# Finer-grained synchronisation in the kernel's tail: per-chunk residual, variance and last accumulator add, and one output store moved to the GpSimd queue

A Trainium2 kernel in raw Bass, reviewed for correctness before it was run.

## The reference

~~~python
import numpy as np
import jax
import jax.numpy as jnp
def _softmax(x, axis=-1):
    return jax.nn.softmax(x, axis=axis)
def _gelu(x):
    return jax.nn.gelu(x, approximate=True)
def _silu(x):
    return jax.nn.silu(x)
def _sigmoid(x):
    return jax.nn.sigmoid(x)
def _layernorm(x, axis=-1, eps=1e-05):
    m = jnp.mean(x, axis=axis, keepdims=True)
    v = jnp.var(x, axis=axis, keepdims=True)
    return (x - m) / jnp.sqrt(v + eps)
def _scatter_add(tgt, idx, src, axis=0):
    return tgt.at[idx].add(src)
def _segment_sum(src, seg, n):
    return jax.ops.segment_sum(src, seg, n)
kernel_name = 'mk_adj_resnorm_d1_adj_r2_68ea5c'
def setup_inputs(seed: int=0):
    np.random.seed(seed)
    _w = jnp.asarray
    def _rec_inputs():
        import jax
        import jax.numpy as jnp
        _gk = jax.random.key(seed)
        x = -0.0005207 + 1.001 * jax.random.normal(jax.random.fold_in(_gk, 1), (4096, 128), jnp.float32)
        _a = jax.random.bernoulli(jax.random.fold_in(_gk, 2), 0.000976562, (4096, 4096))
        _a = jnp.logical_or(_a, jnp.eye(4096, dtype=bool))
        _af = _a.astype(jnp.float32)
        adj = _af
        return (x, adj)
    x, adj = _rec_inputs()
    def _L0_gnn_setup():
        import jax, jax.numpy as jnp
        import numpy as np
        N = 4096
        D_IN = 128
        D_OUT = 128
        key = jax.random.key(seed)
        k_x, k_a, k_w, k_bias = jax.random.split(key, 4)
        x = jax.random.normal(k_x, (N, D_IN), dtype=jnp.float32)
        A_shape = jax.random.randint(k_a, (N, N), 0, 2).astype(jnp.float32)
        A_shape = A_shape.at[jnp.arange(N), jnp.arange(N)].set(1.0)
        lim = 1.0 / np.sqrt(D_IN)
        W = jax.random.uniform(k_w, (D_OUT, D_IN), jnp.float32, -lim, lim)
        bias = jax.random.uniform(k_bias, (D_OUT,), jnp.float32, -lim, lim)
        b = jnp.ones((1,), dtype=jnp.float32)
        return {'x': x, 'A_shape': A_shape, 'W': W, 'bias': bias, 'b': b}
    _L0_gnn_all = _L0_gnn_setup()
    _L0_gnn_in = {k: v for k, v in _L0_gnn_all.items() if k in ('W', 'bias', 'b')}
    del _L0_gnn_all
    return {'x': x, 'adj': adj, 'L0_gnn_W': _L0_gnn_in['W'], 'L0_gnn_bias': _L0_gnn_in['bias'], 'L0_gnn_b': _L0_gnn_in['b']}
def reference(x, adj, L0_gnn_W, L0_gnn_bias, L0_gnn_b):
    import jax
    import jax.numpy as jnp
    def _L0_gnn_ref(x, A_shape, W, bias, b):
        import jax, jax.numpy as jnp
        import numpy as np
        N = 4096
        D_IN = 128
        D_OUT = 128
        y = jnp.linalg.norm(x, axis=-1, keepdims=True)
        A = x @ x.T / (y @ y.T)
        A = A * b
        A = jnp.tanh(A / 8.0) * 8.0
        A = jnp.exp(A) * A_shape
        A = A / jnp.sum(A, axis=-1, keepdims=True)
        x = A @ x
        return x @ W.T + bias
    x = _layernorm(x + _L0_gnn_ref(x, adj, L0_gnn_W, L0_gnn_bias, L0_gnn_b), axis=-1)
    return x
_drawn_inputs = setup_inputs
def setup_inputs(seed=0):
    import zlib
    import numpy as np
    out = dict(_drawn_inputs(seed))
    spreads = {}
    factors = {}
    for name, (base, spread) in spreads.items():
        noise = np.random.default_rng([zlib.crc32(name.encode()), seed]).standard_normal(out[name].shape)
        drawn = base * np.exp(spread * noise) if base else spread * noise
        out[name] = jnp.asarray(drawn.astype(out[name].dtype))
    for name, factor in factors.items():
        out[name] = (out[name] * factor).astype(out[name].dtype)
    return out
~~~

## The kernel before

This version passed the check below.

~~~python
import concourse.bass as bass
from concourse import mybir
from contextlib import ExitStack
def adj_attention_layernorm(nc, x, adj, w, bias, b, out):
    fp32 = mybir.dt.float32
    fp16 = mybir.dt.float16
    ALU = mybir.AluOpType
    ACT = mybir.ActivationFunctionType
    AX = mybir.AxisListType
    N, D = x.shape
    P = 128
    Q = 32
    B = 512
    NB = N // B
    C = B // P
    NC = N // P
    F = D - 1
    SPLIT = 2.0 ** 12
    EPS = 1e-5
    WARM = 21
    NEAR = 3
    UNITS = 1 + NEAR
    FAR = NB // 2
    ABLK = 1 + 2 * NEAR
    RING = ABLK
    LOAD = 16 * (P // Q)
    ctx = ExitStack()
    with ctx:
        def sb(name, shape, dt=fp32):
            return ctx.enter_context(nc.sbuf_tensor(name, shape, dt))
        def pb(name, shape, dt=fp32):
            return ctx.enter_context(nc.psum_tensor(name, shape, dt))
        def sem(name):
            return ctx.enter_context(nc.semaphore(name))
        xrow = sb("xrow", [P, NC, D])
        xs = sb("xs", [P, NC, D])
        xhi = sb("xhi", [P, NC, P], fp16)
        xlo = sb("xlo", [P, NC, P], fp16)
        v = sb("v", [P, NC, D])
        acc = sb("acc", [P, N])
        raw = [sb(f"raw{s}", [P, B // Q, P]) for s in range(RING)]
        dT = [sb(f"dT{s}", [P, C, B]) for s in range(2)]
        xT = [sb(f"xT{s}", [P, C, B]) for s in range(2)]
        E = [sb(f"E{s}", [P, C, B]) for s in range(2)]
        vJ = [sb(f"vJ{s}", [P, C, D]) for s in range(2)]
        vI = sb("vI", [P, C, D])
        xsT = [sb(f"xsT{s}", [P, B]) for s in range(2)]
        ident = sb("ident", [P, P])
        restore = sb("restore", [P, D + 1])
        wrow = sb("wrow", [P, P])
        wcT = sb("wcT", [P, P])
        wsum = sb("wsum", [P, 1])
        wmean = sb("wmean", [P, 1])
        bcol = sb("bcol", [P, 1])
        scale = sb("scale", [P, 1])
        biasb = sb("biasb", [P, D])
        ssq = sb("ssq", [P, NC])
        root = sb("root", [P, NC])
        nrm = sb("nrm", [P, NC])
        quo = sb("quo", [P, NC])
        rn = sb("rn", [P, NC])
        vn = sb("vn", [P, NC])
        rs = sb("rs", [P, NC])
        var = sb("var", [P, NC])
        std = sb("std", [P, NC])
        rstd = sb("rstd", [P, NC])
        xmean = sb("xmean", [P, NC])
        epsc = sb("epsc", [P, 1])
        warm = sb("warm", [P, 3])
        y = xs
        squares = [t[:, :, :].rearrange("p c n -> p (c n)").rearrange("p (j c n) -> p j c n", c=C, n=D)
                   for t in (dT[0], dT[1])]
        junk = sb("junk", [P, C, D])
        S = pb("S", [P, C, B])
        ET = [pb(f"ET{s}", [P, B]) for s in range(2)]
        accD = pb("accD", [P, B])
        accX = pb("accX", [P, B])
        s_x = [sem(f"s_x{J}") for J in range(NB)]
        s_raw = [sem(f"s_raw{s}") for s in range(RING)]
        s_vJ = [sem(f"s_vJ{s}") for s in range(2)]
        s_out = sem("s_out")
        s_w = sem("s_w")
        s_b = sem("s_b")
        s_bias = sem("s_bias")
        s_const = sem("s_const")
        s_id = sem("s_id")
        s_sq = sem("s_sq")
        s_ssq = sem("s_ssq")
        s_root = sem("s_root")
        s_eps = sem("s_eps")
        s_warm = sem("s_warm")
        s_nrm = sem("s_nrm")
        s_xs = sem("s_xs")
        s_wT = sem("s_wT")
        s_wc = sem("s_wc")
        s_xT = sem("s_xT")
        s_hi = sem("s_hi")
        s_cpT = sem("s_cpT")
        s_loV = sem("s_loV")
        s_loP = sem("s_loP")
        s_z = sem("s_z")
        s_v = sem("s_v")
        s_S = sem("s_S")
        s_tanh = sem("s_tanh")
        s_E = sem("s_E")
        s_tr = sem("s_tr")
        s_ET = sem("s_ET")
        s_dmV = sem("s_dmV")
        s_dmP = sem("s_dmP")
        s_xm = sem("s_xm")
        s_dagg = sem("s_dagg")
        s_xagg = sem("s_xagg")
        s_addD = sem("s_addD")
        s_addX = sem("s_addX")
        s_vI = sem("s_vI")
        s_scale = sem("s_scale")
        s_xb = sem("s_xb")
        s_xmean = sem("s_xmean")
        s_xc = sem("s_xc")
        s_fT = sem("s_fT")
        s_rs = sem("s_rs")
        s_y = sem("s_y")
        s_ssy = sem("s_ssy")
        s_std = sem("s_std")
        s_rstd = sem("s_rstd")
        s_o = sem("s_o")
        s_o_end = sem("s_o_end")
        block = ctx.enter_context(nc.Block())
        def block_of(J):
            return slice(C * J, C * J + C)
        def bc(t, J, n):
            return t[:, block_of(J)].unsqueeze(2).to_broadcast([P, C, n])
        def pairs_of(t, first, last):
            return t[:, :].rearrange("p (h j c) -> p h j c", h=2, c=C)[:, :, first:last, :]
        ring_uses = [0] * RING
        far_raw = []
        for k in range(2 * FAR):
            ring_uses[(k - 1) % RING] += 1
            far_raw.append(((k - 1) % RING, LOAD * ring_uses[(k - 1) % RING], k))
        def far_unit(k):
            return dict(g=k, I=k, J=k + FAR, pair=True, pairs=k + 1, group=k, opens=True, closes=True, slot=k % 2,
                        raw=far_raw[2 * k:2 * k + 2], early=k < 2)
        def near_unit(I, u, J=None):
            first = 2 * u - 1 if u else 0
            return dict(g=FAR + UNITS * I + u, I=I, J=J if J is not None else (I + u) & (NB - 1) if u else I, pair=u > 0,
                        pairs=FAR + NEAR * I + u, group=FAR + I, opens=u == 0, closes=u == NEAR, slot=u % 2,
                        turn=UNITS // 2 * (I - 1) + u // 2 + u % 2,
                        raw=[(s, (I + ring_uses[s] + 1) * LOAD, 2 * FAR + ABLK * I + s)
                             for s in range(first, first + (2 if u else 1))],
                        new_I=u == 1, vI=I + 1, early=False)
        straight = [far_unit(k) for k in range(FAR)] + [near_unit(0, u) for u in range(UNITS)]
        last = [near_unit(NB - 1, u) for u in range(UNITS)]
        def place_of(t):
            return t["g"] if isinstance(t["g"], int) and t["g"] < FAR + UNITS else None
        def last_place_of(t):
            return t["g"] - last[0]["g"] if isinstance(t["g"], int) and t["g"] >= last[0]["g"] else None
        FINAL = [NEAR + u for u in range(UNITS)] + [0, 1, NB - 1, 2]
        EARLY = UNITS
        early_chunks = slice(C * FINAL[0], C * FINAL[EARLY - 1] + C)
        def final_of(n):
            half = 1 if n < EARLY else n % 2
            return S[:, 2 * half:2 * half + 2, 0:2 * (D + 2)].rearrange("p a (c n) -> p a c n", c=2)
        x_pairs = xrow[:, :, :].rearrange("p (h j c) d -> p h j c d", h=2, c=C)
        def projection_of(k, h):
            return S[:, 2 + h, :] if k else ET[h][:, :]
        def pair_squares(k):
            return squares[k // 2][:, 2 * (k % 2):2 * (k % 2) + 2]
        def run(engine, step):
            for k, t in enumerate(straight):
                step(t, straight[k - 1] if k >= 1 else None, straight[k - 2] if k >= 2 else None)
            J_regs = [engine.alloc_register(f"J{u}") for u in range(1, UNITS)]
            with engine.Fori(1, NB - 1) as I:
                p2, p1 = near_unit(I - 1, UNITS - 2), near_unit(I - 1, UNITS - 1)
                for u in range(UNITS):
                    J = I
                    if u:
                        engine.reg_alu(J_regs[u - 1], I, u, ALU.add)
                        engine.reg_alu(J_regs[u - 1], J_regs[u - 1], NB - 1, ALU.bitwise_and)
                        J = engine.snap(J_regs[u - 1], min_val=0, max_val=NB - 1)
                    t = near_unit(I, u, J)
                    step(t, p1, p2)
                    p2, p1 = p1, t
            line = [near_unit(NB - 2, UNITS - 2), near_unit(NB - 2, UNITS - 1)] + last
            for k in range(2, len(line)):
                step(line[k], line[k - 1], line[k - 2])
        @block.sync
        def _(sp):
            def load_x(k):
                for J in (k, k + FAR):
                    for q in range(P // Q):
                        src = x[J * B + P * q:J * B + P * q + P, :].rearrange("(c r) d -> r c d", r=Q)
                        sp.dma_start(xrow[Q * q:Q * q + Q, block_of(J), :], src).then_inc(s_x[J], 16)
            sp.dma_start(wrow[:, :], w[:, :]).then_inc(s_w, 16)
            load_x(0)
            load_x(1)
            sp.dma_start(bcol[:, :], b.rearrange("(o n) -> o n", o=1).to_broadcast([P, 1])).then_inc(s_b, 16)
            def load(place, rows, cols):
                slot, _, before = place
                if not isinstance(before, int) or before >= RING:
                    sp.wait_ge(s_tr, before - RING + 1)
                for q in range(P // Q):
                    src = adj[bass.ds(rows * B, B), bass.ds(cols * B + P * q, P)]
                    sp.dma_start(raw[slot][Q * q:Q * q + Q, :, :], src.rearrange("(i r) n -> r i n", r=Q)) \
                        .then_inc(s_raw[slot], 16)
            def step(t, p1, p2):
                load(t["raw"][0], t["I"], t["J"])
                if t["pair"]:
                    load(t["raw"][1], t["J"], t["I"])
                if place_of(t) == 0:
                    sp.dma_start(biasb[:, :], bias.rearrange("(o n) -> o n", o=1).to_broadcast([P, D])) \
                        .then_inc(s_bias, 16)
                    for k in range(2, FAR):
                        load_x(k)
            run(sp, step)
            for n, J in enumerate(FINAL):
                if n < NB - 1:
                    sp.wait_ge(s_o, n + 1)
                else:
                    sp.wait_ge(s_o_end, 1)
                for q in range(P // Q):
                    dst = out[J * B + P * q:J * B + P * q + P, :].rearrange("(c r) d -> r c d", r=Q)
                    sp.dma_start(dst, y[Q * q:Q * q + Q, block_of(J), :]).then_inc(s_out, 16)
            sp.wait_ge(s_out, LOAD * NB)
        @block.gpsimd
        def _(pool):
            nc.gpsimd.memset(ident[:, :], 0.0).then_inc(s_id, 1)
            nc.gpsimd.memset(restore[:, :], 0.0).then_inc(s_id, 1)
            pool.wait_ge(s_id, 2)
            nc.gpsimd.affine_select(out=ident[:, :], in_=ident[:, :], compare_op=ALU.not_equal, fill=1.0, base=0,
                                    pattern=[[-1, P]], channel_multiplier=1).then_inc(s_id, 1)
            nc.gpsimd.affine_select(out=restore[:, 0:F], in_=restore[:, 0:F], compare_op=ALU.not_equal, fill=1.0,
                                    base=0, pattern=[[-1, F]], channel_multiplier=1).then_inc(s_id, 1)
            nc.gpsimd.memset(restore[:, F:D], -1.0).then_inc(s_id, 1)
            pool.wait_ge(s_id, 5)
            nc.gpsimd.affine_select(out=restore[:, F:D], in_=restore[:, F:D], compare_op=ALU.not_equal, fill=0.0,
                                    base=-F, pattern=[[0, 1]], channel_multiplier=1).then_inc(s_id, 1)
            nc.gpsimd.affine_select(out=restore[:, D:D + 1], in_=restore[:, D:D + 1], compare_op=ALU.not_equal,
                                    fill=1.0, base=-F, pattern=[[0, 1]], channel_multiplier=1).then_inc(s_id, 1)
            nc.gpsimd.memset(v[:, :, F:D], 1.0).then_inc(s_const, 1)
            nc.gpsimd.memset(acc[:, :], 0.0).then_inc(s_const, 1)
            def lower_part(k):
                pool.wait_ge(s_cpT, 2 * k + 2)
                rows = block_of(k + FAR)
                nc.gpsimd.tensor_tensor(xlo[:, rows, :].rearrange("p c n -> p (c n)"), xsT[1][:, :],
                                        xhi[:, rows, :].rearrange("p c n -> p (c n)"), ALU.subtract) \
                    .then_inc(s_loP, 1)
            def scaled(k):
                pool.wait_ge(s_nrm, 5 * min(k, 2) + 5)
                for J in (k, k + FAR):
                    nc.gpsimd.tensor_tensor(xs[:, block_of(J), :], xrow[:, block_of(J), :], bc(rn, J, D), ALU.mult) \
                        .then_inc(s_xs, 1)
            scaled(1)
            def step(t, p1, p2):
                if place_of(t) is not None and 1 <= place_of(t) < FAR - 1:
                    scaled(place_of(t) + 1)
                pool.wait_ge(s_tr, t["raw"][0][2] + 1)
                pool.wait_ge(s_E, t["g"] * 2 + 2)
                for c in range(C // 2, C):
                    nc.gpsimd.tensor_tensor(dT[t["slot"]][:, c, :], E[t["slot"]][:, c, :], dT[t["slot"]][:, c, :],
                                            ALU.mult).then_inc(s_dmP, 1)
                k = place_of(t)
                if k is not None and k < FAR:
                    if k + 1 < FAR:
                        lower_part(k + 1)
                    pool.wait_ge(s_xs, 2 * k + 2)
                    if k == 0:
                        pool.wait_ge(s_bias, 16)
                    for J in (k, k + FAR):
                        part = xrow[:, block_of(J), :]
                        nc.gpsimd.tensor_tensor(part, part, biasb[:, :].unsqueeze(1).to_broadcast([P, C, D]),
                                                ALU.add).then_inc(s_xb, 1)
                elif k is not None:
                    for n, J in enumerate((k - FAR, k)):
                        pool.wait_ge(s_xmean, 2 * (k - FAR) + n + 1)
                        part = xrow[:, block_of(J), :]
                        nc.gpsimd.tensor_tensor(part, part, bc(xmean, J, D), ALU.subtract).then_inc(s_xc, 1)
            run(pool, step)
            for n, J in enumerate(FINAL[:-1]):
                pool.wait_ge(s_rstd, 1 if n < EARLY else n - EARLY + 2)
                nc.gpsimd.tensor_tensor(y[:, block_of(J), :], y[:, block_of(J), :], bc(rstd, J, D), ALU.mult) \
                    .then_inc(s_o, 1)
        @block.scalar
        def _(act):
            act.wait_ge(s_eps, 1)
            def table_of(func, n):
                nc.scalar.activation(warm[:, n:n + 1], epsc[:, :], func).then_inc(s_warm, 1)
            table_of(ACT.Sqrt, 0)
            def squared(k):
                for J in (k, k + FAR):
                    act.wait_ge(s_x[J], LOAD)
                nc.scalar.activation(pair_squares(k), x_pairs[:, :, k], ACT.Square).then_inc(s_sq, 1)
            def rooted(first, last):
                act.wait_ge(s_ssq, 2 * min(last, 2) + max(last - 2, 0))
                nc.scalar.activation(pairs_of(root, first, last), pairs_of(ssq, first, last), ACT.Sqrt) \
                    .then_inc(s_root, 1)
            def squared_and_summed(k, h):
                J = k + FAR * h
                act.wait_ge(s_x[J], LOAD)
                for c in range(C):
                    m = C * J + c
                    done = nc.scalar.activation(pair_squares(k)[:, h, c], xrow[:, m, :], ACT.Square,
                                                accum_out=ssq[:, m:m + 1])
                done.then_inc(s_ssq, 1)
            squared_and_summed(0, 0)
            squared_and_summed(0, 1)
            rooted(0, 1)
            squared_and_summed(1, 0)
            def operands(k):
                for h in range(2):
                    act.wait_ge(s_xT, 2 * k + h + 1)
                    nc.scalar.activation(xhi[:, block_of(k + FAR * h), :].rearrange("p c n -> p (c n)"),
                                         S[:, h, :], ACT.Copy).then_inc(s_hi, 1)
                    if k >= 1 and h == 0:
                        act.wait_ge(s_z, 2 * k)
                        act.wait_ge(s_loV, k + 1)
                        if k >= 2:
                            act.wait_ge(s_loP, k - 1)
                    nc.scalar.activation(xsT[h][:, :], S[:, h, :], ACT.Copy).then_inc(s_cpT, 1)
            operands(0)
            squared_and_summed(1, 1)
            rooted(1, 2)
            act.wait_ge(s_b, 16)
            nc.scalar.activation(scale[:, :], bcol[:, :], ACT.Copy, scale=1.0 / (8.0 * SPLIT * SPLIT)) \
                .then_inc(s_scale, 1)
            table_of(ACT.Tanh, 1)
            act.wait_ge(s_scale, 1)
            def copy_v(dst, blk, s_done):
                act.dma_start(dst[:, :, :], v[:, bass.ds(blk * C, C), :]).then_inc(s_done, 16)
            def step(t, p1, p2):
                k = place_of(t)
                in_loop = not isinstance(t["g"], int)
                if k == FAR + NEAR - 1:
                    act.wait_ge(s_v, NB)
                    act.wait_ge(s_const, 1)
                    copy_v(vI, 0, s_vI)
                if in_loop and p1["new_I"]:
                    act.wait_ge(s_xagg, p1["pairs"] - 1)
                    copy_v(vI, p1["I"], s_vI)
                if in_loop or k == FAR + NEAR:
                    act.wait_ge(s_dagg, p2["g"] + 1)
                    copy_v(vJ[t["slot"]], t["J"], s_vJ[t["slot"]])
                for h in range(2):
                    half = S[:, 2 * h:2 * h + 2, :]
                    act.wait_ge(s_S, t["g"] * 2 + (h + 1))
                    nc.scalar.activation(half, half, ACT.Tanh, scale=scale[:, :]).then_inc(s_tanh, 1)
                    if h == 0 and not t["early"]:
                        act.wait_ge(s_dmV, p2["g"] * 2 + 2)
                        act.wait_ge(s_dmP, p2["g"] * 2 + 2)
                        act.wait_ge(s_ET, p2["pairs"] * C)
                    act.wait_ge(s_tanh, t["g"] * 2 + (h + 1))
                    nc.scalar.activation(E[t["slot"]][:, 2 * h:2 * h + 2, :], half, ACT.Exp, scale=8.0) \
                        .then_inc(s_E, 1)
                if k == 0:
                    squared(2)
                if k is not None and k + 1 < FAR:
                    operands(k + 1)
                if k == 0:
                    squared(3)
                    rooted(2, FAR)
                    table_of(ACT.Tanh, 2)
                if k is not None and k >= FAR:
                    for n, J in enumerate((k - FAR, k)):
                        before = 2 * (k - FAR) + n
                        act.wait_ge(s_xb, before + 1)
                        if before >= 1:
                            act.wait_ge(s_xmean, before)
                        for m in range(C * J, C * J + C):
                            done = nc.scalar.activation(junk[:, m % C, :], xrow[:, m, :], ACT.Copy, scale=1.0 / D,
                                                        accum_out=xmean[:, m:m + 1])
                        done.then_inc(s_xmean, 1)
                if last_place_of(t) is not None:
                    variance(last_place_of(t))
            def variance(n):
                if n == 0:
                    act.wait_ge(s_xmean, NB)
                else:
                    act.wait_ge(s_ssy, n)
                act.wait_ge(s_y, n + 1)
                for m in range(C * FINAL[n], C * FINAL[n] + C):
                    done = nc.scalar.activation(junk[:, m % C, :], y[:, m, :], ACT.Square, accum_out=var[:, m:m + 1])
                done.then_inc(s_ssy, 1)
            def deviation(n, chunks):
                act.wait_ge(s_ssy, n + 1)
                nc.scalar.activation(std[:, chunks], var[:, chunks], ACT.Sqrt, scale=1.0 / D, bias=epsc[:, :]) \
                    .then_inc(s_std, 1)
            run(act, step)
            deviation(EARLY - 1, early_chunks)
            for n in range(EARLY, NB):
                variance(n)
                deviation(n, block_of(FINAL[n]))
        @block.vector
        def _(dve):
            def summed(k):
                dve.wait_ge(s_sq, k - 1)
                nc.vector.tensor_reduce(pairs_of(ssq, k, k + 1)[:, :, 0], pair_squares(k), axis=AX.X, op=ALU.add) \
                    .then_inc(s_ssq, 1)
            def norms(first, last):
                part = lambda t: pairs_of(t, first, last)
                n = 5 * first
                dve.wait_ge(s_root, first + 1)
                nc.vector.reciprocal(part(quo), part(root)).then_inc(s_nrm, 1)
                dve.wait_ge(s_nrm, n + 1)
                nc.vector.tensor_tensor(part(quo), part(quo), part(ssq), ALU.mult).then_inc(s_nrm, 1)
                dve.wait_ge(s_nrm, n + 2)
                nc.vector.tensor_tensor(part(quo), part(quo), part(root), ALU.add).then_inc(s_nrm, 1)
                dve.wait_ge(s_nrm, n + 3)
                nc.vector.tensor_scalar(part(vn), part(quo), 0.5 / SPLIT, None, ALU.mult).then_inc(s_nrm, 1)
                dve.wait_ge(s_nrm, n + 4)
                nc.vector.reciprocal(part(rn), part(vn)).then_inc(s_nrm, 1)
            def lower_part(k, h=0):
                dve.wait_ge(s_cpT, 2 * k + h + 1)
                rows = block_of(k + FAR * h)
                nc.vector.tensor_tensor(xlo[:, rows, :].rearrange("p c n -> p (c n)"), xsT[h][:, :],
                                        xhi[:, rows, :].rearrange("p c n -> p (c n)"), ALU.subtract) \
                    .then_inc(s_loV, 1)
            def projected(k):
                for h in range(2):
                    J = k + FAR * h
                    dve.wait_ge(s_z, 2 * k + h + 1)
                    nc.vector.tensor_tensor(v[:, block_of(J), 0:F],
                                            projection_of(k, h).rearrange("p (c n) -> p c n", n=D)[:, :, 0:F],
                                            bc(vn, J, F), ALU.mult).then_inc(s_v, 1)
            nc.vector.memset(epsc[:, :], EPS).then_inc(s_eps, 1)
            dve.wait_ge(s_wT, 1)
            nc.vector.tensor_reduce(wsum[:, :], accD[:, 0:P], axis=AX.X, op=ALU.add).then_inc(s_wc, 1)
            dve.wait_ge(s_wc, 1)
            nc.vector.tensor_scalar(wmean[:, :], wsum[:, :], 1.0 / D, None, ALU.mult).then_inc(s_wc, 1)
            dve.wait_ge(s_wc, 2)
            nc.vector.tensor_scalar(wcT[:, :], accD[:, 0:P], wmean[:, 0:1], None, ALU.subtract).then_inc(s_wc, 1)
            norms(0, 1)
            dve.wait_ge(s_nrm, 5)
            for J in (0, FAR):
                nc.vector.tensor_tensor(xs[:, block_of(J), :], xrow[:, block_of(J), :], bc(rn, J, D), ALU.mult) \
                    .then_inc(s_xs, 1)
            lower_part(0)
            lower_part(0, 1)
            norms(1, 2)
            projected(0)
            dve.wait_ge(s_const, 2)
            def transposes(place, dst):
                slot, arrived, _ = place
                dve.wait_ge(s_raw[slot], arrived)
                nc.vector.transpose(dst[:, :, :].rearrange("p c (k q r) -> p c q k r", q=P // Q, r=Q),
                                    raw[slot][:, :, :].rearrange("p i (c r) -> p c i r", r=Q)).then_inc(s_tr, 1)
            def add(total, rows, done):
                part = acc[:, bass.ds(rows * B, B)]
                nc.vector.tensor_tensor(part, total[:, :], part, ALU.add).then_inc(done, 1)
            def add_d(p):
                dve.wait_ge(s_dagg, p["g"] + 1)
                dve.wait_ge(s_addX, p["pairs"] - 1)
                if not isinstance(p["group"], int) or p["group"] > 0:
                    dve.wait_ge(s_addD, p["group"])
                add(accD, p["I"], s_addD)
            def add_x(p):
                dve.wait_ge(s_xagg, p["pairs"])
                if not isinstance(p["pairs"], int) or p["pairs"] > 1:
                    dve.wait_ge(s_addX, p["pairs"] - 1)
                    dve.wait_ge(s_addD, p["group"])
                add(accX, p["J"], s_addX)
            def adds(p):
                if p["closes"]:
                    add_d(p)
                if p["pair"]:
                    add_x(p)
            def residual(n):
                J = FINAL[n]
                sums = final_of(n)[:, :, :, D]
                if n == 0:
                    dve.wait_ge(s_xc, NB)
                dve.wait_ge(s_fT, n + 1)
                nc.vector.reciprocal(rs[:, block_of(J)].rearrange("p (a c) -> p a c", a=2), sums).then_inc(s_rs, 1)
                dve.wait_ge(s_rs, n + 1)
                for c in range(C):
                    m = C * J + c
                    done = nc.vector.scalar_tensor_tensor(y[:, m, :], final_of(n)[:, c // 2, c % 2, 0:D],
                                                          rs[:, m:m + 1], xrow[:, m, :], ALU.mult, ALU.add)
                done.then_inc(s_y, 1)
            def reciprocal_of_std(count, chunks):
                dve.wait_ge(s_std, count)
                nc.vector.reciprocal(rstd[:, chunks], std[:, chunks]).then_inc(s_rstd, 1)
            def step(t, p1, p2):
                s = t["slot"]
                if place_of(t) == 1:
                    norms(2, FAR)
                if place_of(t) in (0, 1):
                    dve.wait_ge(s_ssq, 2 * t["g"] + 4)
                if not t["early"]:
                    dve.wait_ge(s_dagg, p2["g"] + 1)
                transposes(t["raw"][0], dT[s])
                if p2 is not None:
                    adds(p2)
                if t["pair"]:
                    if not t["early"]:
                        dve.wait_ge(s_xagg, p2["pairs"])
                    transposes(t["raw"][1], xT[s])
                dve.wait_ge(s_E, t["g"] * 2 + 1)
                dve.wait_ge(s_tr, t["raw"][-1][2] + 1)
                for c in range(C // 2):
                    nc.vector.tensor_tensor(dT[s][:, c, :], E[s][:, c, :], dT[s][:, c, :], ALU.mult) \
                        .then_inc(s_dmV, 1)
                k = place_of(t)
                n = last_place_of(t)
                if n == 0:
                    residual(n)
                if t["pair"]:
                    for c in range(C):
                        if c == 2 and k == 0:
                            summed(2)
                        if c == 2 and k is not None and k + 1 < FAR:
                            lower_part(k + 1)
                        if c == 2 and k == 0:
                            summed(3)
                        if c == 2 and k is not None and k + 1 < FAR:
                            projected(k + 1)
                        if c == 2 and n is not None:
                            residual(n)
                        dve.wait_ge(s_ET, (t["pairs"] - 1) * C + (c + 1))
                        nc.vector.tensor_tensor(xT[s][:, c, :], ET[c % 2][:, :], xT[s][:, c, :], ALU.mult) \
                            .then_inc(s_xm, 1)
            run(dve, step)
            adds(last[-2])
            reciprocal_of_std(1, early_chunks)
            residual(EARLY)
            residual(EARLY + 1)
            reciprocal_of_std(2, block_of(FINAL[EARLY]))
            add_d(last[-1])
            residual(EARLY + 2)
            reciprocal_of_std(3, block_of(FINAL[EARLY + 1]))
            add_x(last[-1])
            reciprocal_of_std(4, block_of(FINAL[EARLY + 2]))
            residual(EARLY + 3)
            end = block_of(FINAL[-1])
            reciprocal_of_std(5, end)
            dve.wait_ge(s_rstd, 5)
            nc.vector.tensor_tensor(y[:, end, :], y[:, end, :], bc(rstd, FINAL[-1], D), ALU.mult).then_inc(s_o_end, 1)
        @block.tensor
        def _(pe):
            pe.wait_ge(s_id, 7)
            pe.wait_ge(s_w, 16)
            nc.tensor.transpose(accD[:, 0:P], wrow[:, :], ident[:, :]).then_inc(s_wT, 1)
            for n in range(WARM):
                nc.tensor.matmul(accX[:, 0:P], ident[:, :], ident[:, :], start=n == 0, stop=n == WARM - 1)
            def transpose_x(k):
                if k >= 1:
                    pe.wait_ge(s_E, 2 * k)
                for h in range(2):
                    pe.wait_ge(s_xs, 2 * k + h + 1)
                    for c in range(C):
                        done = nc.tensor.transpose(S[:, h, P * c:P * c + P], xs[:, C * (k + FAR * h) + c, :],
                                                   ident[:, :])
                    done.then_inc(s_xT, 1)
            def project(k):
                if k == 0:
                    pe.wait_ge(s_wc, 3)
                for h in range(2):
                    pe.wait_ge(s_cpT, 2 * k + h + 1)
                    for c in range(C):
                        done = nc.tensor.matmul(projection_of(k, h)[:, P * c:P * c + P], xsT[h][:, P * c:P * c + P],
                                                wcT[:, :], start=True, stop=True)
                    done.then_inc(s_z, 1)
            transpose_x(0)
            project(0)
            def by_block(part):
                return part[:, :, :].rearrange("p (j c) n -> p j (c n)", c=C)
            def cosines(t):
                k = place_of(t)
                if k is not None and k < FAR:
                    pe.wait_ge(s_cpT, 2 * k + 2)
                    pe.wait_ge(s_loV, k + 2)
                    if k >= 1:
                        pe.wait_ge(s_loP, k)
                for c in range(C):
                    if k is not None and 1 <= k < FAR and c == 2:
                        pe.wait_ge(s_v, 2 * k + 2)
                    if last_place_of(t) is not None and last_place_of(t) >= 1 and c == 2:
                        pe.wait_ge(s_y, last_place_of(t))
                    if not (isinstance(t["g"], int) and t["g"] == 0) and c % 2 == 0:
                        pe.wait_ge(s_E, t["g"] * 2 - 1 + c // 2)
                    for n, (left, right) in enumerate(((xhi, xhi), (xhi, xlo), (xlo, xhi))):
                        done = nc.tensor.matmul(S[:, c, :], by_block(left)[:, t["J"], P * c:P * c + P],
                                                by_block(right)[:, t["I"], :],
                                                start=n == 0, stop=n == 2)
                    if c % 2:
                        done.then_inc(s_S, 1)
            def reads_v(p):
                return place_of(p) is not None or last_place_of(p) is not None
            def aggregate_d(p):
                direct = reads_v(p)
                if not direct:
                    pe.wait_ge(s_vJ[p["slot"]], (p["turn"] + 1) * 16)
                if p["opens"] and not (isinstance(p["group"], int) and p["group"] == 0):
                    pe.wait_ge(s_addD, p["group"])
                for c in range(C):
                    if c == 0:
                        pe.wait_ge(s_dmV, p["g"] * 2 + 2)
                    if c == C // 2:
                        pe.wait_ge(s_dmP, p["g"] * 2 + 2)
                    v_of_J = v[:, C * p["J"] + c, :] if direct else vJ[p["slot"]][:, c, :]
                    done = nc.tensor.matmul(accD[:, :], v_of_J, dT[p["slot"]][:, c, :],
                                            start=p["opens"] and c == 0, stop=p["closes"] and c == C - 1)
                done.then_inc(s_dagg, 1)
            def aggregate_x(p, h):
                direct = reads_v(p)
                if h == 0:
                    if not direct:
                        pe.wait_ge(s_vI, p["vI"] * 16)
                    if not isinstance(p["pairs"], int) or p["pairs"] > 1:
                        pe.wait_ge(s_addX, p["pairs"] - 1)
                    pe.wait_ge(s_xm, p["pairs"] * C)
                for c in range(2 * h, 2 * h + 2):
                    v_of_I = v[:, C * p["I"] + c, :] if direct else vI[:, c, :]
                    done = nc.tensor.matmul(accX[:, :], v_of_I, xT[p["slot"]][:, c, :],
                                            start=c == 0, stop=c == C - 1)
                if h == 1:
                    done.then_inc(s_xagg, 1)
            def transpose_E(t, h):
                pe.wait_ge(s_E, t["g"] * 2 + 2)
                if place_of(t) == 0:
                    pe.wait_ge(s_v, 2)
                    pe.wait_ge(s_const, 1)
                for k in range(2 * h, 2 * h + 2):
                    if k < 2:
                        if isinstance(t["pairs"], int) and t["pairs"] == 1:
                            pass
                        else:
                            pe.wait_ge(s_xm, (t["pairs"] - 1) * C - (1 - k))
                    else:
                        pe.wait_ge(s_xm, (t["pairs"] - 1) * C + (k - 1))
                    for c in range(C):
                        done = nc.tensor.transpose(ET[k % 2][:, P * c:P * c + P],
                                                   E[t["slot"]][:, c, P * k:P * k + P], ident[:, :])
                    done.then_inc(s_ET, 1)
            def finish(n):
                J = FINAL[n]
                if n < EARLY:
                    pe.wait_ge(s_E, last[n]["g"] * 2 + 2)
                    pe.wait_ge(s_addX, FAR + NEAR * J)
                    pe.wait_ge(s_addD, FAR + J + 1)
                elif n < NB - 2:
                    pe.wait_ge(s_addX, last[n - EARLY + 1]["pairs"])
                elif n == NB - 2:
                    pe.wait_ge(s_addD, last[-1]["group"] + 1)
                else:
                    pe.wait_ge(s_addX, last[-1]["pairs"])
                if n >= EARLY + 1:
                    pe.wait_ge(s_y, max(n - 1, EARLY))
                for c in range(C):
                    m = C * J + c
                    done = nc.tensor.matmul(final_of(n)[:, c // 2, c % 2, 0:D + 1], acc[:, P * m:P * m + P],
                                            restore[:, :], start=True, stop=True)
                done.then_inc(s_fT, 1)
            def step(t, p1, p2):
                cosines(t)
                if p1 is not None:
                    aggregate_d(p1)
                k = place_of(t)
                more = k is not None and k + 1 < FAR
                n = last_place_of(t)
                for h in range(2):
                    if more and h == 1:
                        project(k + 1)
                    if n == 0 and h == 1:
                        finish(n)
                    if t["pair"]:
                        transpose_E(t, h)
                    if n is not None and n >= 1 and h == 0:
                        finish(n)
                    if more and h == 0:
                        transpose_x(k + 1)
                    if p1 is not None and p1["pair"]:
                        aggregate_x(p1, h)
            run(pe, step)
            finish(EARLY)
            aggregate_d(last[-1])
            finish(EARLY + 1)
            aggregate_x(last[-1], 0)
            finish(EARLY + 2)
            aggregate_x(last[-1], 1)
            finish(EARLY + 3)
def kernel(x, adj, L0_gnn_W, L0_gnn_bias, L0_gnn_b):
    import numpy as np
    import concourse.bacc as bacc
    from concourse.bass_utils import run_bass_kernel_spmd
    nc = bacc.Bacc("TRN2", target_bir_lowering=False, num_devices=1)
    arrays = dict(x=x, adj=adj, w=L0_gnn_W, bias=L0_gnn_bias, b=L0_gnn_b)
    arrays = {f"in_{k}": np.ascontiguousarray(a) for k, a in arrays.items()}
    ins = [nc.dram_tensor(k, a.shape, mybir.dt.from_np(a.dtype), kind="ExternalInput").ap() for k, a in arrays.items()]
    out = nc.dram_tensor("out", x.shape, mybir.dt.float32, kind="ExternalOutput").ap()
    adj_attention_layernorm(nc, *ins, out)
    return run_bass_kernel_spmd(nc, [arrays], core_ids=[0]).results[0]["out"]
~~~

## The change

The change shortens the serial tail after the last adjacency block. The residual signals each 128-row chunk, so ScalarE can start squaring before all four chunks are written. The last accumulator add is cut into four column pieces, so TensorE can start the final matmul of each chunk as its piece lands. One of the eight output blocks is stored from the GpSimd queue with its own semaphore, which takes some issue work off the Sync queue.

~~~diff
--- before.py
+++ after.py
@@ -111,8 +111,9 @@
         s_dagg = sem("s_dagg")
         s_xagg = sem("s_xagg")
         s_addD = sem("s_addD")
         s_addX = sem("s_addX")
+        s_add_end = sem("s_add_end")
         s_vI = sem("s_vI")
         s_scale = sem("s_scale")
         s_xb = sem("s_xb")
         s_xmean = sem("s_xmean")
@@ -124,8 +125,9 @@
         s_std = sem("s_std")
         s_rstd = sem("s_rstd")
         s_o = sem("s_o")
         s_o_end = sem("s_o_end")
+        s_out_pool = sem("s_out_pool")
         block = ctx.enter_context(nc.Block())
         def block_of(J):
             return slice(C * J, C * J + C)
         def bc(t, J, n):
@@ -182,8 +184,12 @@
                     p2, p1 = p1, t
             line = [near_unit(NB - 2, UNITS - 2), near_unit(NB - 2, UNITS - 1)] + last
             for k in range(2, len(line)):
                 step(line[k], line[k - 1], line[k - 2])
+        def store(engine, J, s_done):
+            for q in range(P // Q):
+                dst = out[J * B + P * q:J * B + P * q + P, :].rearrange("(c r) d -> r c d", r=Q)
+                engine.dma_start(dst, y[Q * q:Q * q + Q, block_of(J), :]).then_inc(s_done, 16)
         @block.sync
         def _(sp):
             def load_x(k):
                 for J in (k, k + FAR):
@@ -216,12 +222,12 @@
                 if n < NB - 1:
                     sp.wait_ge(s_o, n + 1)
                 else:
                     sp.wait_ge(s_o_end, 1)
-                for q in range(P // Q):
-                    dst = out[J * B + P * q:J * B + P * q + P, :].rearrange("(c r) d -> r c d", r=Q)
-                    sp.dma_start(dst, y[Q * q:Q * q + Q, block_of(J), :]).then_inc(s_out, 16)
-            sp.wait_ge(s_out, LOAD * NB)
+                if n != EARLY - 1:
+                    store(sp, J, s_out)
+            sp.wait_ge(s_out, LOAD * (NB - 1))
+            sp.wait_ge(s_out_pool, LOAD)
         @block.gpsimd
         def _(pool):
             nc.gpsimd.memset(ident[:, :], 0.0).then_inc(s_id, 1)
             nc.gpsimd.memset(restore[:, :], 0.0).then_inc(s_id, 1)
@@ -278,8 +284,11 @@
             for n, J in enumerate(FINAL[:-1]):
                 pool.wait_ge(s_rstd, 1 if n < EARLY else n - EARLY + 2)
                 nc.gpsimd.tensor_tensor(y[:, block_of(J), :], y[:, block_of(J), :], bc(rstd, J, D), ALU.mult) \
                     .then_inc(s_o, 1)
+                if n == EARLY - 1:
+                    pool.wait_ge(s_o, EARLY)
+                    store(pool, J, s_out_pool)
         @block.scalar
         def _(act):
             act.wait_ge(s_eps, 1)
             def table_of(func, n):
@@ -374,10 +383,11 @@
                 if n == 0:
                     act.wait_ge(s_xmean, NB)
                 else:
                     act.wait_ge(s_ssy, n)
-                act.wait_ge(s_y, n + 1)
-                for m in range(C * FINAL[n], C * FINAL[n] + C):
+                for c in range(C):
+                    m = C * FINAL[n] + c
+                    act.wait_ge(s_y, C * n + c + 1)
                     done = nc.scalar.activation(junk[:, m % C, :], y[:, m, :], ACT.Square, accum_out=var[:, m:m + 1])
                 done.then_inc(s_ssy, 1)
             def deviation(n, chunks):
                 act.wait_ge(s_ssy, n + 1)
@@ -471,11 +481,10 @@
                 nc.vector.reciprocal(rs[:, block_of(J)].rearrange("p (a c) -> p a c", a=2), sums).then_inc(s_rs, 1)
                 dve.wait_ge(s_rs, n + 1)
                 for c in range(C):
                     m = C * J + c
-                    done = nc.vector.scalar_tensor_tensor(y[:, m, :], final_of(n)[:, c // 2, c % 2, 0:D],
-                                                          rs[:, m:m + 1], xrow[:, m, :], ALU.mult, ALU.add)
-                done.then_inc(s_y, 1)
+                    nc.vector.scalar_tensor_tensor(y[:, m, :], final_of(n)[:, c // 2, c % 2, 0:D], rs[:, m:m + 1],
+                                                   xrow[:, m, :], ALU.mult, ALU.add).then_inc(s_y, 1)
             def reciprocal_of_std(count, chunks):
                 dve.wait_ge(s_std, count)
                 nc.vector.reciprocal(rstd[:, chunks], std[:, chunks]).then_inc(s_rstd, 1)
             def step(t, p1, p2):
@@ -525,9 +534,13 @@
             reciprocal_of_std(2, block_of(FINAL[EARLY]))
             add_d(last[-1])
             residual(EARLY + 2)
             reciprocal_of_std(3, block_of(FINAL[EARLY + 1]))
-            add_x(last[-1])
+            dve.wait_ge(s_xagg, last[-1]["pairs"])
+            dve.wait_ge(s_addX, last[-1]["pairs"] - 1)
+            for c in range(C):
+                part = acc[:, B * FINAL[-1] + P * c:B * FINAL[-1] + P * c + P]
+                nc.vector.tensor_tensor(part, accX[:, P * c:P * c + P], part, ALU.add).then_inc(s_add_end, 1)
             reciprocal_of_std(4, block_of(FINAL[EARLY + 2]))
             residual(EARLY + 3)
             end = block_of(FINAL[-1])
             reciprocal_of_std(5, end)
@@ -572,9 +585,9 @@
                 for c in range(C):
                     if k is not None and 1 <= k < FAR and c == 2:
                         pe.wait_ge(s_v, 2 * k + 2)
                     if last_place_of(t) is not None and last_place_of(t) >= 1 and c == 2:
-                        pe.wait_ge(s_y, last_place_of(t))
+                        pe.wait_ge(s_y, C * last_place_of(t))
                     if not (isinstance(t["g"], int) and t["g"] == 0) and c % 2 == 0:
                         pe.wait_ge(s_E, t["g"] * 2 - 1 + c // 2)
                     for n, (left, right) in enumerate(((xhi, xhi), (xhi, xlo), (xlo, xhi))):
                         done = nc.tensor.matmul(S[:, c, :], by_block(left)[:, t["J"], P * c:P * c + P],
@@ -639,14 +652,14 @@
                 elif n < NB - 2:
                     pe.wait_ge(s_addX, last[n - EARLY + 1]["pairs"])
                 elif n == NB - 2:
                     pe.wait_ge(s_addD, last[-1]["group"] + 1)
-                else:
-                    pe.wait_ge(s_addX, last[-1]["pairs"])
                 if n >= EARLY + 1:
-                    pe.wait_ge(s_y, max(n - 1, EARLY))
+                    pe.wait_ge(s_y, C * max(n - 1, EARLY))
                 for c in range(C):
                     m = C * J + c
+                    if n == NB - 1:
+                        pe.wait_ge(s_add_end, c + 1)
                     done = nc.tensor.matmul(final_of(n)[:, c // 2, c % 2, 0:D + 1], acc[:, P * m:P * m + P],
                                             restore[:, :], start=True, stop=True)
                 done.then_inc(s_fT, 1)
             def step(t, p1, p2):
~~~

## The check

The check is the build for the chip, then a run in the instruction-level simulator with its race detector on. The run must end, and the outputs must be finite and agree with the reference within bounds. The ways it can end:

A. it passes
B. a data race: two accesses to the same memory (SBUF, PSUM or DRAM) that nothing orders, a PSUM bank conflict among them
C. a semaphore race: a wait that different increments can meet, or an increment or clear that is not ordered with a wait and can change what the wait sees
D. deadlock or hang: instructions wait on each other for ever, whether the build finds the cycle, the simulator stops, or the run times out
E. NaN or inf turns up in an output or on the way
F. wrong values: finite, but they differ from the reference by more than the check allows
G. a read of memory that was never written or still holds another tile's data, or an access out of bounds
H. the build refuses the kernel: no space, an operand or instruction that the hardware rules do not allow, or a check of the builder such as low-precision accumulation
I. the chip stops the program with an error

## The review, before the run

**`s_y`, now four increments per residual.** VectorE is the only incrementer, in `residual(0..7)` order, so the total is 32. Every waiter was rescaled.
- `variance(n)` waits `C * n + c + 1` before chunk `c`. The last chunk waits 4n+4, so all four writes of `y` are covered before `s_ssy` rises.
- `cosines` waits `C * last_place_of(t)`: 4, 8, 12. Residuals 0, 1 and 2 have therefore left S banks 2 and 3 before they are rewritten.
- `finish` waits `C * max(n - 1, EARLY)`: 16, 20 and 24 for n = 5, 6, 7. `final_of` uses banks 2–3 for n<4 and for odd n, and banks 0–1 for n = 4 and 6. So n=5 needs residuals 0–3 (16), n=6 needs residual 4 (20), and n=7 needs residual 5 (24). All match.

No old-scale wait on `s_y` remains. Partial counts from one in-order engine are already the pattern with `s_xm`.

**Last add, `s_add_end`.** `last[-1]` has I=7 and J=(7+3)&7=2, and `FINAL[-1]` is 2. `acc[:, B * FINAL[-1] + P * c ...]` is therefore the region `add_x` used. `finish(7)` reads `acc[:, P*m...]` with m=8+c, which is column 1024+128c, the same piece. It waits `c + 1` first.

While TensorE reads piece 0, VectorE may write piece 1; the columns are disjoint. TensorE writes S banks 2–3 while VectorE reads accX, a different PSUM bank.

**Dropped wait on `s_addD`.** The old `add_x` waited `s_addD >= group`, here 11. `add_d(last[-1])` runs earlier on the same engine and already waits `dve.wait_ge(s_addD, p["group"])` with 11. That covers the close of block 2's own group (count 7). The group-11 add writes block 7, which is disjoint. `s_addX >= 27` and `s_xagg >= 28` are kept.

**Dropped increment of `s_addX` to 28.** Its only waiter was the removed `else` in `finish`. The remaining tail waits need `last[1]["pairs"]` = 26 and `last[2]["pairs"]` = 27, both still reached by `adds`.

**Deadlock in the tail.**
- VectorE runs residual 4, residual 5, `add_d`, residual 6, the four adds, residual 7.
- TensorE runs finish 4, `aggregate_d`, finish 5, first half of `aggregate_x`, finish 6, second half, finish 7.
- `finish(6)` needs `s_addD` 12 and `s_y` 20; both come before residual 6. The adds need `s_xagg` 28, issued before `finish(7)`, and `s_addX` 27.
- The reciprocal before the adds needs `s_std` 3. That needs residual 5, already issued. No cycle appears.

**Store from GpSimd.** This deserves the least trust, since it is a new queue for this kernel. The block is J=6 (n=3). `pool.wait_ge(s_o, EARLY)` waits for the fourth multiply to complete, and that multiply writes exactly this part of `y`. Nothing writes the block afterwards.

Four DMAs of 16 give `s_out_pool` 64 = `LOAD`, and Sync waits for it. Sync skips only `n == EARLY - 1`, so `s_out` reaches 7·64 = 448 = `LOAD * (NB - 1)`. The semaphore is not shared with the hardware queue. Source and destination are both fp32 with the same shapes as the Sync stores, so there is no cast. The destination rows are disjoint from all other stores.

The descriptor scratch fits. The SBUF tensors total about 200 KiB per partition, and the Trainium skill's SBUF page leaves about 208 KiB after the scratch.

**Reuse of `y` by the scaling.** The GpSimd multiply waits `s_rstd`, which follows `s_std`, `s_ssy` and all four `s_y` chunk waits. ScalarE's reads and VectorE's writes are both ordered before it.

**Safe by inspection.** `junk[:, m % C, :]` still uses slot `c`, guarded by `s_ssy`. Each split add takes one PSUM input. The local `part` in the vector body does not leak into inner functions. Two more semaphores bring the total to under 80. The arithmetic is unchanged, so the numerics are unchanged.

Chances: A 0.91, B 0.03, C 0.02, D 0.01, E 0.00, F 0.01, G 0.00, H 0.02, I 0.00.

Forecast: A

## The result

The version passed the check.

## Which parts matter

Each of these was run through the same check:

- the change without its part at lines 220 to 282 (from `for q in range(P // Q):`) of the kernel before: passed the check
- the change without its part at lines 475 to 529 (from `done = nc.vector.scalar_tensor_tensor(y[:, m, :], final_of(n)[:, c // `) of the kernel before: deadlocked ("DeadlockException: Deadlock detected! / simulate(): machine quiescent with 14 timeline(s) still parked — deadlock: /   core 0 I-1048: parked on DeviceAcquire { device: Engine { engine: Activation, component: WAIT_STAGE }, role: OTHER, parts: DeviceParts { mask: 65535, mode: 0 } }")
- the change without its part at lines 576 to 649 (from `pe.wait_ge(s_y, last_place_of(t))`) of the kernel before: failed with a data race ("PsumBankConflict: PSUM bank conflict (core 0): PE WRITE(S) and the earlier DVE READ(S) both use PSUM bank 2, partitions 0-31, and nothing orders them: the earlier instruction is DVE instruction #297 and engine PE is only synchronized with DVE instructions through #296. Two engines may not access one 2048-byte PSUM bank within the same 32-partition quadrant at the same time, reads included and whether or not their bytes overlap (here partitions 0-127 on DVE and 0-127 on PE): the bank is one single-ported RAM per partition and the hardware does not arbitra")

## Why

The riskiest edit is the change of scale on `s_y`. VectorE now raises it four times per residual, so every count a waiter compares against must be rescaled in the same change. Three kinds of waiter exist, and all three were moved.

ScalarE's `variance(n)` waits `act.wait_ge(s_y, C * n + c + 1)` before each chunk and so reaches 4n+4 before it raises `s_ssy`. TensorE's `cosines` waits `pe.wait_ge(s_y, C * last_place_of(t))`, which is 4, 8 and 12. `finish` waits `C * max(n - 1, EARLY)`, which is 16, 20 and 24 for n = 5, 6 and 7.

Two runs show that both sides are needed. With the TensorE side (lines 576 to 649) left out, the check reports a PSUM bank conflict on bank 2. `cosines` of `last[1]` would then wait only for 1, the completion of residual 0's chunk 0. Chunk 1 also reads the first bank of the upper half of `S`, since `c // 2` is 0 for both. The message fits: TensorE is ordered with VectorE only through the instruction just before the read that collides. The left-out part also holds the `s_add_end` wait. Without it, `finish(7)` would wait for `s_addX` of 28, which now stops at 27, but the race was reported first.

With the VectorE side (lines 475 to 529) left out, the run deadlocks.
- ScalarE reaches `variance(0)` at the end of its `last[0]` step and waits for `s_y` of 2 at chunk 1.
- Residual 0 gives only 1. The next increment is residual 1, in VectorE's `last[1]` step.
- There it comes after `dve.wait_ge(s_E, t["g"] * 2 + 1)`. ScalarE raises that count only in its own `last[1]` step, after `variance(0)`.

The message names an instruction parked on Activation's wait stage, which agrees. It does not name the semaphore.

The split last add holds by arithmetic. `last[-1]` has J = (7+3)&7 = 2, which is `FINAL[-1]`, so the four pieces `B * FINAL[-1] + P * c` are the columns `finish(7)` reads as `P * m` with m = 8 + c. It waits `pe.wait_ge(s_add_end, c + 1)` before each piece. The wait on `s_addD` that `add_x` carried is covered by `add_d(last[-1])`, which waits for 11 earlier on the same engine. `s_addX` no longer reaches 28, and its only waiter for that value was deleted. A piece offset by one column block, or a wait of `c` instead of `c + 1`, would let TensorE read sums not yet added (not run).

The GpSimd store is self-contained. `pool.wait_ge(s_o, EARLY)` covers the fourth multiply, the last writer of block 6. Sync skips exactly that block, so `s_out` reaches 7 × 64 and `s_out_pool` reaches 64, and Sync waits for both. Leaving the part out (lines 220 to 282) also passes, so nothing else depends on it.

Some points are not settled. No run isolates the split add from the `s_y` increments, because both sit in one left-out part. The per-chunk waits in `variance`, the pool's own `s_o` wait and the final `s_out_pool` wait were never removed alone. Whether the tail got shorter is not shown.

## On a chip

The pass says nothing about time: the new store is the kernel's first DMA from the GpSimd queue, and the Trainium skill's SBUF page says its descriptors cannot be written while VectorE holds the shared port pair in a 2-port mode, so the store may be delayed. Whether any VectorE work in the tail does that here, and whether the store gains anything, rests on nothing shown.

## The review in hindsight

The forecast was right. The deciding step was the audit of `s_y`, which listed every waiter with its new value and concluded "No old-scale wait on `s_y` remains." The two runs that broke are the two sides of that audit: old thresholds on TensorE gave the bank conflict, and old increments on VectorE gave the deadlock.

The step on the dropped `s_addX` increment was also sound: "Its only waiter was the removed `else` in `finish`", with 26 and 27 shown as still reached.

The review placed its least trust in the GpSimd store. The runs show that part can be removed with no effect on the result, while the `s_y` rescale is the part where one side without the other fails. This is a matter of ranking, not a wrong step, since the store was closed with its own counts.

## What to carry to other kernels

When a semaphore goes from one increment per group to one per member, list every wait on it on every engine and rescale them all together. Here, thresholds left too low gave a PSUM bank conflict, and increments left too few gave a deadlock. When an increment is dropped, find every waiter for the value that is no longer reached. For PSUM, count to the other engine's last access to the bank, read or write, because two engines' accesses to one bank and quadrant at the same time collide even at disjoint columns, as the bank-conflict message says.
